# A change to a kernel

A Trainium2 kernel in raw Bass. Each change is traced through the code before it is run; then its result is given, and at the end why.

## The inputs

The reference program's inputs, by name, type and shape:

~~~text
x: float32 [8, 512, 512]
ctx_1024: float32 [8, 77, 512]
mask_BxS2_ik0: int32 [8, 77]
mask_BxS2_bk0: bool [8, 77]
L0_xattn_Wq: float32 [512, 512]
L0_xattn_bq: float32 [512]
L0_xattn_Wk: float32 [512, 512]
L0_xattn_bk: float32 [512]
L0_xattn_Wv: float32 [512, 512]
L0_xattn_bv: float32 [512]
L0_xattn_Wo: float32 [512, 512]
L0_xattn_bo: float32 [512]
L0_ffn_slot_init: float32 [64, 512]
L0_ffn_w1: float32 [1024, 256]
L0_ffn_b1: float32 [256]
L0_ffn_w2: float32 [256, 64]
L0_ffn_b2: float32 [64]
L0_ffn_tau: float32 [1]
L0_ffn_Wih: float32 [1536, 512]
L0_ffn_Whh: float32 [1536, 512]
L0_ffn_bih: float32 [1536]
L0_ffn_bhh: float32 [1536]
L0_ffn_wq: float32 [512, 128]
L0_ffn_bq: float32 [128]
L0_ffn_wk: float32 [512, 128]
L0_ffn_bk: float32 [128]
L0_ffn_wv: float32 [512, 512]
L0_ffn_bv: float32 [512]
L0_ffn_ln_g: float32 [512]
L0_ffn_ln_b: float32 [512]
L0_ffn_wvp: float32 [512, 512]
L0_ffn_bvp: float32 [512]
L0_ffn_wo: float32 [512, 512]
L0_ffn_bo: float32 [512]
L1_xattn_ln_x_g: float32 [512]
L1_xattn_ln_x_b: float32 [512]
L1_xattn_ln_l_g: float32 [512]
L1_xattn_ln_l_b: float32 [512]
L1_xattn_Wq: float32 [512, 1024]
L1_xattn_Wkv: float32 [512, 2048]
L1_xattn_Wout: float32 [1024, 512]
L1_xattn_ln_o_g: float32 [512]
L1_xattn_ln_o_b: float32 [512]
L1_ffn_Wg: float32 [8, 512]
L1_ffn_ln_scale: float32 [8, 512]
L1_ffn_ln_bias: float32 [8, 512]
L1_ffn_W1: float32 [8, 512, 128]
L1_ffn_b1: float32 [8, 128]
L1_ffn_W2: float32 [8, 128, 512]
L1_ffn_b2: float32 [8, 512]
~~~

## The kernel

This version passes the check below. Parts that the changes do not touch are left out, as marked.

~~~python
from contextlib import ExitStack
import numpy as np
import concourse.bass as bass
from concourse import mybir
F32 = mybir.dt.float32
F32R = mybir.dt.float32r
I32 = mybir.dt.int32
U32 = mybir.dt.uint32
ALU = mybir.AluOpType
ACT = mybir.ActivationFunctionType
AX = mybir.AxisListType.X
P = 128
EPS = 1e-5
# ... lines 14 to 16 left out
class Signal:
    def __init__(self, sem, orders):
        self.sem, self.known, self.order, self.same = sem, orders.get(sem.name), [], {}
        self.lead, self.reached = False, 0
        orders[sem.name] = self.order
    @property
    def per(self):
        return len(self.known) if self.known else 1
    def mark(self, *name):
        if name not in self.order and not self.lead:
            self.order.append(name)
        return self.sem, 1
    def start(self, engine):
        engine.sem_inc(self.sem, self.per)
    def due(self, engine, *name):
        if self.lead:
            self.lead_up(engine, *name)
    def lead_up(self, engine, *name):
        until = self.ordinal(name) - 1 if name else self.per
        if self.reached:
            engine.wait_ge(self.sem, self.reached)
        if until > self.reached:
            engine.sem_inc(self.sem, until - self.reached)
        self.reached = until + 1
# ... lines 41 to 46 left out
    def at(self, i, *name):
        return self.sem, i * self.per + (self.per + self.ordinal(name))
    def before(self, i, *name):
        return self.sem, i * self.per + self.ordinal(name)
# ... lines 51 to 53 left out
    def sb(self, name, shape, dt=F32):
        return self.ctx.enter_context(self.nc.sbuf_tensor(f"{self.name}_{name}", shape, dt))
    def ps(self, name, shape):
        return self.ctx.enter_context(self.nc.psum_tensor(f"{self.name}_{name}", shape, F32))
    def sem(self, name):
        return self.ctx.enter_context(self.nc.semaphore(f"{self.name}_{name}"))
    def steps(self, name):
        return Signal(self.sem(name), self.orders)
def wait_apart(engine, step, passed):
    engine.wait_ge(*step)
    engine.sem_inc(passed, 1)
def f32(ap):
    return ap.bitcast(F32)
# ... lines 67 to 81 left out
    def on_sync(sp, first=0, end=len(weights)):
# ... lines 83 to 99 left out
        self.tiles, self.units = tiles, units
# ... lines 101 to 106 left out
        return self.units[max(m for m in range(len(self.units)) if m % r == n % r)], True
def take(engine, banks, read, i, unit):
    last, earlier = banks.user_before(unit)
    for signal in read:
        if signal.has("read", *last):
            engine.wait_ge(*(signal.before if earlier else signal.at)(i, "read", *last))
def build_layer0(nc, orders, a, x1_s, alphaT_s, si_s):
    B, T, D = a["x"].shape
    SK = a["ctx_1024"].shape[1]
    SKP = SK + SK % 2
    C, NT = D // P, T // P
# ... lines 118 to 121 left out
    NS = a["L0_ffn_slot_init"].shape[0]
# ... lines 123 to 125 left out
    with ExitStack() as ctx:
        st = Stage(nc, ctx, "l0", orders)
        sb, sem = st.sb, st.sem
        pair = lambda name, shape: (sb(name + "_hi", shape, F32R), sb(name + "_lo", shape, F32R))
        ident = sb("ident", [P, P])
        minus_half = sb("minus_half", [P, NT])
        ones = sb("ones", [P, P])
# ... lines 133 to 144 left out
        x1 = sb("x1", [P, NT, D])
        cx = sb("cx", [SK, D])
# ... lines 147 to 149 left out
        stats = sb("stats", [P, NT, 6])
        mv = sb("mv", [P, NT, 2])
        ve = sb("ve", [P, NT])
        rstd = sb("rstd", [P, NT])
        xn = sb("xn", [P, NT, D])
        xT = pair("xT", [P, C, T])
        cT = pair("cT", [P, C, SKP])
# ... lines 157 to 177 left out
        aT = sb("aT", [NS, T])
# ... lines 179 to 182 left out
        setup = sem("setup")
        passed = sem("passed")
        small = sem("small")
# ... lines 186 to 190 left out
        pe_s, act_s, dve_s, pool_s = (st.steps(n) for n in ("products", "act", "dve", "rstd"))
# ... lines 192 to 197 left out
        rows = lambda w: w.rearrange("(c p) n -> p c n", p=P)
# ... lines 199 to 205 left out
        smalls = [(slots0, a["L0_ffn_slot_init"]), (w1s, rows(a["L0_ffn_w1"][D:2 * D, :])),
# ... lines 207 to 212 left out
        units = [("xT", c) for c in range(C)]
# ... lines 214 to 225 left out
        banks = Banks(bank, units)
        block = ctx.enter_context(nc.Block())
        @block.sync
        def _(sp):
# ... lines 230 to 235 left out
            def load_context(i, last=None):
                one = lambda ap: ap[bass.ds(i, 1)]
# ... lines 238 to 243 left out
            def store(i):
                one = lambda ap: ap[bass.ds(i, 1)]
# ... lines 246 to 267 left out
        def _(pool):
# ... lines 269 to 278 left out
            def invert(i, ln):
                wait_apart(pool, dve_s.at(i, ln, "var"), passed)
                pool_s.due(pool, ln, "ve")
                pool.tensor_scalar(ve[:, :], mv[:, :, 1], EPS, None, ALU.add).then_inc(*pool_s.mark(ln, "ve"))
                pool.wait_ge(*pool_s.at(i, ln, "ve"))
                pool_s.due(pool, ln, "rstd")
                pool.tensor_tensor(rstd[:, :], ve[:, :], minus_half[:, :], ALU.pow).then_inc(*pool_s.mark(ln, "rstd"))
# ... lines 286 to 293 left out
        def _(pe):
# ... lines 295 to 313 left out
            def project(out, w, m0, m1, x, n0, n1, chunks=C):
                for k in range(chunks):
                    last = product(pe, out, (w[0][:, k, m0:m1], w[1][:, k, m0:m1]),
# ... lines 317 to 426 left out
        def _(act):
# ... lines 428 to 457 left out
            with act.Fori(0, B) as i:
                hi = lambda *args, **kw: hi_of(i, *args, **kw)
# ... lines 460 to 509 left out
        def _(dve):
# ... lines 511 to 581 left out
            with dve.Fori(0, B) as i:
                lo = lambda *args: lo_of(i, *args)
                def normalise(src, ln, step):
                    dve.wait_ge(*step)
                    for t in range(NT):
                        dve.tensor_scalar(xn[:, t, :], src[:, t, :], mv[:, t, 0:1], rstd[:, t:t + 1],
                                          ALU.subtract, ALU.mult).then_inc(*dve_s.mark(ln, "xn", t))
                dve.wait_ge(*pe_s.before(i, "si"))
                dve.wait_ge(*dve_s.before(i, "ln1", "var"))
# ... lines 591 to 602 left out
                def softmax_end(c):
# ... lines 604 to 609 left out
                    dve.tensor_tensor(E[:, :, hs, :], E[:, :, hs, :], rs[:, :, hs].unsqueeze(3).to_broadcast([P, NT, HC, SK]),
                                      ALU.mult).then_inc(*dve_s.mark("probs", c))
# ... lines 612 to 632 left out
                for t in range(NT):
                    dve.wait_ge(*pe_s.at(i, "Wo", t))
                    dve.tensor_tensor(x1[:, t, :], banks["Wo", t][:, :], x[:, t, :], ALU.add).then_inc(*dve_s.mark("read", "Wo", t))
                    dve.wait_ge(*dve_s.at(i, "read", "Wo", t))
                    dve.tensor_tensor(x1[:, t, :], x1[:, t, :], bo_bc[:, :], ALU.add).then_inc(*dve_s.mark("res", t))
# ... lines 638 to 644 left out
                dve.wait_ge(*dve_s.at(i, "ln2", "var"))
# ... lines 646 to 658 left out
                wait_apart(dve, dve_s.at(i, "read", "L"), passed)
                for t in range(NT):
                    dve.max(top[:, t, :], L[:, t, :]).then_inc(*dve_s.mark("top", t))
                wait_apart(dve, dve_s.at(i, "top", NT - 1), passed)
# ... lines 663 to 670 left out
                dve.tensor_tensor(el[:, :, :], el[:, :, :], rest[:, :, :], ALU.mult).then_inc(*dve_s.mark("kept"))
# ... lines 672 to 676 left out
                dve.wait_ge(*pe_s.before(i, "si"))
# ... lines 678 to 681 left out
                dve.wait_ge(*pe_s.at(i, "aT"))
                dve.wait_ge(aT_out, i * 16 + 16)
                dve.tensor_copy(aT[:, :], banks["aT",][0:NS, :]).then_inc(*dve_s.mark("aT"))
                dve.wait_ge(*pe_s.at(i, "si"))
                dve.tensor_scalar(den[:, :], banks["den",][0:NS, 0:1], 1e-8, None, ALU.add).then_inc(*dve_s.mark("read", "den"))
# ... lines 687 to 690 left out
                dve.tensor_scalar(si[:, :], banks["si",][0:NS, :], den[:, :], None, ALU.mult).then_inc(*dve_s.mark("si"))
def vdiag(tile, C, HC, p, hd, sk):
    return tile[0:sk, :, :].rearrange("k c (h w) -> k c h w", h=HC)[:, :, :, 0:hd]
def build_slots(nc, orders, a, si_s, vo_s):
    B = si_s.shape[0]
    NS, D = a["L0_ffn_slot_init"].shape
    DQ = a["L0_ffn_wq"].shape[1]
    C = D // P
    BS = B * NS
    NP = BS // P
    SCALE = float(DQ) ** -0.5
    with ExitStack() as ctx:
        st = Stage(nc, ctx, "sl", orders)
        sb, sem = st.sb, st.sem
        ident = sb("ident", [P, P])
        minus_half = sb("minus_half", [P, NP])
# ... lines 707 to 725 left out
        stats, mv = sb("stats", [P, NP, 6]), sb("mv", [P, NP, 2])
        rstd = sb("rstd", [P, NP])
        yT = siT
        svT = SnT
        vo = y
        bank = [st.ps(f"bank{n}", [P, 512]) for n in range(8)]
        setup, small, si_in, out = sem("setup"), sem("small"), sem("si_in"), sem("out")
        w_in = {n: sem(n + "_in") for n in ("WihT", "WhhT", "wqk", "wv", "wvp", "wo")}
        pe_s, act_s, dve_s, pool_s = (st.steps(n) for n in ("products", "act", "dve", "rstd"))
        rows = lambda w: w.rearrange("(c p) n -> p c n", p=P)
        units = [("siT", c) for c in range(C)] + [("gh", n) for n in range(3)]
# ... lines 737 to 741 left out
        banks = Banks(bank, units)
# ... lines 743 to 760 left out
        smalls = [(S0T[:, :, :], rows(a["slot_init_T"])), (bih[:, :], a["L0_ffn_bih"]), (bhh[:, :], a["L0_ffn_bhh"]),
# ... lines 762 to 766 left out
        def _(sp):
            sp.dma_start(si[:, :, :], si_s.rearrange("(j b) s d -> (b s) j d", j=NP)).then_inc(si_in, 16)
            sp.dma_start(WhhT[:, :, :], rows(a["Whh_T"])).then_inc(w_in["WhhT"], 16)
            sp.dma_start(WihT[:, :, :], rows(a["Wih_T"])).then_inc(w_in["WihT"], 16)
            sp.dma_start(wq[:, :, :], rows(a["L0_ffn_wq"])).then_inc(w_in["wqk"], 16)
            sp.dma_start(wk[:, :, :], rows(a["L0_ffn_wk"])).then_inc(w_in["wqk"], 16)
            for n, t in (("wv", wv), ("wvp", wvp), ("wo", wo)):
                sp.dma_start(t[:, :, :], rows(a["L0_ffn_" + n])).then_inc(w_in[n], 16)
            for j in range(NP):
                sp.wait_ge(*dve_s.at(0, "vo", j))
                sp.dma_start(vo_s[2 * j:2 * j + 2].rearrange("b s d -> (b s) d"), vo[:, j, :]).then_inc(out, 16)
            sp.wait_ge(out, 16 * NP)
        @block.gpsimd
        def _(pool):
            pool.sem_inc(pool_s.sem, pool_s.per)
            make_identity(pool, ident, setup)
            pool.memset(minus_half[:, :], -0.5).then_inc(setup, 1)
            pool.memset(A[:, :, :], 0.0).then_inc(setup, 1)
            pool.wait_ge(*dve_s.at(0, "var"))
            pool.tensor_scalar(rstd[:, :], mv[:, :, 1], EPS, None, ALU.add).then_inc(*pool_s.mark("ve"))
            pool.wait_ge(*pool_s.at(0, "ve"))
            pool.tensor_tensor(rstd[:, :], rstd[:, :], minus_half[:, :], ALU.pow).then_inc(*pool_s.mark("rstd"))
        @block.tensor
        def _(pe):
            pe.sem_inc(pe_s.sem, pe_s.per)
            pe.wait_ge(setup, 4)
            pe.wait_ge(si_in, 16)
            def unit(*name):
                if banks.user_before(name)[1] is False:
                    take(pe, banks, (act_s, dve_s), 0, name)
                return banks[name]
            def matmuls(out, w, m0, m1, x, n0, n1):
                for k in range(C):
                    last = pe.matmul(out, w[:, k, m0:m1], x[:, k, n0:n1], start=(k == 0), stop=(k == C - 1))
                return last
            for c in range(C):
                ps = unit("siT", c)
                for j in range(NP):
                    m = pe.transpose(ps[:, j * P:(j + 1) * P], si[:, j, c * P:(c + 1) * P], ident[:, :])
                m.then_inc(*pe_s.mark("siT", c))
            pe.wait_ge(small, 16 * len(smalls))
            pe.wait_ge(w_in["WhhT"], 16)
            for n in range(3):
                ps = unit("gh", n)
                for c in range(C):
                    m = matmuls(ps[:, c * NS:(c + 1) * NS], WhhT, n * D + c * P, n * D + (c + 1) * P, S0T, 0, NS)
# ... lines 813 to 828 left out
            for j in range(NP):
# ... lines 830 to 835 left out
                pe.transpose(ps[:, 0:P], A[:, j, :], ident[:, :]).then_inc(*pe_s.mark("AT", j))
                ps = unit("y", j)
                pe.wait_ge(*dve_s.at(0, "AT", j))
                for c in range(C):
                    cols = slice(c * P, (c + 1) * P)
                    pe.matmul(ps[:, cols], AT[:, j, :], v[:, j, cols], start=True, stop=False)
                    m = pe.matmul(ps[:, cols], SnT[:, c, j * P:(j + 1) * P], ident[:, :], start=False, stop=True)
                m.then_inc(*pe_s.mark("y", j))
            for c in range(C):
                ps = unit("yT", c)
                for j in range(NP):
                    pe.wait_ge(*dve_s.at(0, "yn", j))
                    m = pe.transpose(ps[:, j * P:(j + 1) * P], y[:, j, c * P:(c + 1) * P], ident[:, :])
# ... lines 849 to 856 left out
            for j in range(NP):
                ps = unit("vo", j)
                matmuls(ps[:, :], svT, j * P, (j + 1) * P, wo, 0, D).then_inc(*pe_s.mark("vo", j))
        @block.scalar
        def _(act):
            act.sem_inc(act_s.sem, act_s.per)
            for dst, src in smalls:
                act.dma_start(dst, src).then_inc(small, 16)
            act.wait_ge(small, 16 * len(smalls))
# ... lines 866 to 874 left out
            for j in range(NP):
                act.wait_ge(*dve_s.at(0, "amx", j))
                for b in range(2):
                    s = slice(b * NS, (b + 1) * NS)
# ... lines 879 to 881 left out
        def _(dve):
            dve.sem_inc(dve_s.sem, dve_s.per)
            dve.wait_ge(setup, 4)
            dve.wait_ge(small, 16 * len(smalls))
            def copy(name, dst, *bias):
                dve.wait_ge(*pe_s.at(0, *name))
                if bias:
                    m = dve.tensor_scalar(dst, banks[name][:, :], bias[0], None, ALU.add)
# ... lines 890 to 894 left out
            dve.tensor_tensor(bhh[:, 0:2 * C], bhh[:, 0:2 * C], bih[:, 0:2 * C], ALU.add).then_inc(*dve_s.mark("b"))
            dve.wait_ge(*dve_s.at(0, "b"))
            for n in range(3):
                dve.wait_ge(*pe_s.at(0, "gh", n))
                for c in range(C):
                    g = n * C + c
                    dve.tensor_scalar(gh[:, g, :], banks["gh", n][:, c * NS:(c + 1) * NS], bhh[:, g:g + 1], None, ALU.add)\
                       .then_inc(*dve_s.mark("gh", n, c))
            dve.wait_ge(*dve_s.at(0, "gh", 2, C - 1))
            by_batch = lambda t: t.rearrange("p (b s) -> p b s", b=B)
            same = lambda t: t.unsqueeze(1).to_broadcast([P, B, NS])
            for c in range(C):
# ... lines 907 to 911 left out
                dve.tensor_tensor(r, gi[0], same(gh[:, c, :]), ALU.add).then_inc(*dve_s.mark("r in", c))
                dve.wait_ge(*pe_s.at(0, "gi", c, 1))
                dve.tensor_tensor(z, gi[1], same(gh[:, C + c, :]), ALU.add).then_inc(*dve_s.mark("z in", c))
                dve.wait_ge(*act_s.at(0, "r", c))
                dve.tensor_tensor(r, r, same(gh[:, 2 * C + c, :]), ALU.mult).then_inc(*dve_s.mark("r*h", c))
                dve.wait_ge(*dve_s.at(0, "r*h", c))
                dve.wait_ge(*pe_s.at(0, "gi", c, 2))
                dve.tensor_tensor(n, gi[2], r, ALU.add).then_inc(*dve_s.mark("n in", c))
# ... lines 920 to 922 left out
                dve.tensor_tensor(r, r, z, ALU.mult).then_inc(*dve_s.mark("z*", c))
                dve.wait_ge(*dve_s.at(0, "z*", c))
                dve.tensor_tensor(by_batch(SnT[:, c, :]), r, n, ALU.add).then_inc(*dve_s.mark("S", c))
            copy(("q",), qT[:, :], bq[:, 0:1])
            copy(("k",), kT[:, :], bk[:, 0:1])
            for j in range(NP):
                copy(("v", j), v[:, j, :])
            for j in range(NP):
                dve.wait_ge(*pe_s.at(0, "A", j))
                for b in range(2):
                    s = slice(b * NS, (b + 1) * NS)
                    m = dve.reduce_max(amx[s, j:j + 1], banks["A", j][s, s], AX)
                m.then_inc(*dve_s.mark("max", j))
                dve.wait_ge(*dve_s.at(0, "max", j))
                dve.tensor_scalar(amx[:, j:j + 1], amx[:, j:j + 1], -SCALE, None, ALU.mult).then_inc(*dve_s.mark("amx", j))
                dve.wait_ge(*act_s.at(0, "A", j, 1))
                dve.reciprocal(asum[:, j:j + 1], asum[:, j:j + 1]).then_inc(*dve_s.mark("rsum", j))
                dve.wait_ge(*dve_s.at(0, "rsum", j))
                dve.tensor_scalar(A[:, j, :], A[:, j, :], asum[:, j:j + 1], None, ALU.mult).then_inc(*dve_s.mark("A", j))
                copy(("AT", j), AT[:, j, :])
                dve.wait_ge(*pe_s.at(0, "y", j))
                dve.tensor_tensor(y[:, j, :], banks["y", j][:, :], bv_bc[:, :], ALU.add).then_inc(*dve_s.mark("y+bv", j))
                dve.wait_ge(*dve_s.at(0, "y+bv", j))
                dve.bn_stats(stats[:, j, :], y[:, j, :]).then_inc(*dve_s.mark("stats", j))
                dve.wait_ge(*dve_s.at(0, "stats", j))
                m = dve.bn_aggr(mv[:, j, :], stats[:, j, :])
            m.then_inc(*dve_s.mark("var"))
            dve.wait_ge(*dve_s.at(0, "var"))
            dve.wait_ge(*pool_s.at(0, "rstd"))
            for j in range(NP):
                dve.tensor_scalar(y[:, j, :], y[:, j, :], mv[:, j, 0:1], rstd[:, j:j + 1], ALU.subtract, ALU.mult)\
                   .then_inc(*dve_s.mark("normed", j))
                dve.wait_ge(*dve_s.at(0, "normed", j))
                dve.tensor_tensor(y[:, j, :], y[:, j, :], g_bc[:, :], ALU.mult).then_inc(*dve_s.mark("*g", j))
                dve.wait_ge(*dve_s.at(0, "*g", j))
                dve.tensor_tensor(y[:, j, :], y[:, j, :], b_bc[:, :], ALU.add).then_inc(*dve_s.mark("yn", j))
            for c in range(C):
                copy(("yT", c), yT[:, c, :])
            for c in range(C):
                copy(("sv", c), svT[:, c, :], bvp[:, c:c + 1])
            for j in range(NP):
                copy(("vo", j), vo[:, j, :])
def build_latents(nc, orders, a, x1_s, alphaT_s, vo_s, x2_s, z_s):
    B, T, D = x1_s.shape
    SK = a["ctx_1024"].shape[1]
    Z = z_s[0].shape[3]
    C, NT = D // P, T // P
    NS = vo_s.shape[1]
    NL = NT + 1
    with ExitStack() as ctx:
        st = Stage(nc, ctx, "la", orders)
        sb, sem = st.sb, st.sem
# ... lines 975 to 985 stand in the diff
        full = two("full", [P, C, Z])
        z_hi, z_lo = two("z_hi", [P, C, Z], F32R), two("z_lo", [P, C, Z], F32R)
        bank = [st.ps(f"bank{n}", [P, 512]) for n in range(8)]
        setup, small = sem("setup"), sem("small")
        passed = sem("passed")
        ins = [{n: sem(f"{n}_in{m}") for n in ("x1", "aT", "vo", "cx")} for m in range(2)]
        x2_out, z_out = [sem(f"x2_out{m}") for m in range(2)], [sem(f"z_out{m}") for m in range(2)]
# ... lines 993 to 999 stand in the diff
                dve_s.alias(("read", "x2", m, t), ("x2", m, t))
# ... lines 1001 to 1082 stand in the diff
                                       scale=gain["l"][0][:, c:c + 1], bias=gain["l"][1][:, c:c + 1])\
                           .then_inc(*act_s.mark("full", m, c))
                    act.wait_ge(*pe_s.at(i, "cT", m))
                    for c in range(C):
# ... lines 1087 to 1133 stand in the diff
                           .then_inc(*dve_s.mark("lo", m, c))
class Claims:
    def __init__(self, name, orders):
        self.known, self.order = orders.get(name), []
        orders[name] = self.order
    def before(self, bank, unit):
        self.order.append((bank, unit))
        if not self.known:
            return unit, True
        n = len(self.order) - 1
        earlier = [u for b, u in self.known[:n] if b == bank]
        if earlier:
            return earlier[-1], False
        return [u for b, u in self.known if b == bank][-1], True
def build_perceiver(nc, orders, a, z_s, o_s):
    B = z_s[0].shape[0]
    C, Z = z_s[0].shape[2], z_s[0].shape[3]
    INNER = a["L1_xattn_Wq"].shape[1]
    SK = a["ctx_1024"].shape[1]
    T = a["x"].shape[1]
    SKP = Z - T
    NK = T + SK
    NT = T // P
    HD, H = 64, INNER // 64
    NPAIR = H // 2
    NC = NT + 1
    QH = 4
    SCALE = HD ** -0.5
    MASKED = 2.0 ** 126
    KEYS = [P] * NT + [SK]
    with ExitStack() as ctx:
        st = Stage(nc, ctx, "pa", orders)
        sb, sem = st.sb, st.sem
        two = lambda name, shape, dt=F32: [sb(f"{name}{n}", shape, dt) for n in range(2)]
        pair = lambda name, shape: (sb(name + "_hi", shape, F32R), sb(name + "_lo", shape, F32R))
        ident = sb("ident", [P, P])
        one_row = sb("one_row", [1, P])
        ones = sb("ones", [1, P], F32R)
        mask_words = sb("mask_words", [1, B * SK // 4], I32)
        mask_u = mask_words[:, :].bitcast(mybir.dt.uint8)
        mrow = sb("mrow", [1, B, SKP], F32R)
        z = pair("z", [P, C, Z])
        Wq = pair("Wq", [P, C, INNER])
        Wkv = pair("Wkv", [P, C, 2 * INNER])
        U = [two(f"U{m}", [P, T], F32R) for m in range(2)]
        Uc = two("Uc", [P, NPAIR, SKP], F32R)
        Qh = [two(f"Qh{m}", [P, T], F32R) for m in range(2)]
        Ql = [two(f"Ql{m}", [P, T], F32R) for m in range(2)]
        V = two("V", [P, NC, QH, P], F32R)
        Pr = two("Pr", [P, NT, NK + 1])
# ... lines 1184 to 1191 left out
        setup, mask_in, consts = sem("setup"), sem("mask_in"), sem("consts")
# ... lines 1193 to 1195 left out
        pe_s, act_s, dve_s = (st.steps(n) for n in ("products", "act", "dve"))
# ... lines 1197 to 1199 left out
        rows = lambda w: w.rearrange("(c p) n -> p c n", p=P)
        weights = []
        half = lambda w, n: w[:, :, n * 512:(n + 1) * 512]
        for name, tile, n in (("Wq", Wq, 0), ("Wkv", Wkv, 0), ("Wkv", Wkv, 1), ("Wkv", Wkv, 2), ("Wq", Wq, 1), ("Wkv", Wkv, 3)):
            weights.append((half(rows(a["L1_xattn_" + name]), n), half(tile[0], n), half(tile[1], n)))
# ... lines 1205 to 1213 left out
        lead = [("Q", 0), ("Kr", 0), ("Kc", 0), ("Kr", 1), ("Kc", 1), ("K", 0), ("V", 0, 0), ("V", 0, 2)]
# ... lines 1215 to 1220 left out
        begins.update(zip((60, 62, 63, 64, 65, 66, 68, 70), lead))
# ... lines 1222 to 1224 left out
        for n in range((H + 2) * NT + 1):
            h, t = divmod(n, NT)
            for kind, units in (("rsum", scored(n - 1)), ("norm", scored(n - 1)), ("least", scored(n))):
                dve_work += [(kind,) + u for u in units if kind != "norm" or u[1] not in ON_ACT]
# ... lines 1229 to 1258 left out
        def wait(engine, signal, i, earlier, *name):
            engine.wait_ge(*(signal.before if earlier else signal.at)(i, *name))
        block = ctx.enter_context(nc.Block())
        @block.sync
        def _(sp):
            sp.dma_start(mask_words[:, :], a["mask_BxS2_bk0"]).then_inc(mask_in, 16)
            w_sync(sp, 0, for_lead)
            def load(i):
                for n in range(2):
                    sp.dma_start(f32(z[n][:, :, :]), z_s[n][bass.ds(i, 1)].rearrange("b p c z -> p (b c) z")).then_inc(z_in, 16)
            def duplicate(i, p):
                m = p % 2
                sp.wait_ge(*act_s.at(i, "hi", "Q", p, 0))
                sp.dma_start(f32(Qh[m][0][HD:P, :]), f32(Qh[m][0][0:HD, :])).then_inc(dup[m], 16)
                sp.wait_ge(*act_s.at(i, "hi", "Q", p, 1))
                sp.dma_start(f32(Qh[m][1][0:HD, :]), f32(Qh[m][1][HD:P, :])).then_inc(dup[m], 16)
            def one_round(i, coming):
# ... lines 1276 to 1278 left out
                load(coming)
                duplicate(i, 0)
            load(0)
            w_sync(sp, for_lead, len(weights))
            duplicate(-1, 0)
            with sp.Fori(0, B - 1) as i:
                one_round(i, i + 1)
            one_round(B - 1, B - 1)
            sp.wait_ge(dup[0], 32 * (B * NPAIR // 2 + 1))
        @block.gpsimd
        def _(pool):
            make_identity(pool, ident, setup)
# ... lines 1291 to 1297 left out
        def _(pe):
# ... lines 1299 to 1301 left out
            def claim(i, u, b):
                last, earlier = claims.before(b, u)
                for s in (act_s, dve_s):
                    if s.has("read", *last):
                        wait(pe, s, i, earlier, "read", *last)
                return bank[b] if b in bank else S[int(b[1])]
            def project(u, part):
                ps, kind = bank[bank_of(u)], u[0]
                if kind == "Kr":
                    for k in part:
                        last = product(pe, ps[0:SK, :], [x[:, k, T:T + SK] for x in z],
                                       [w[:, k, u[1] * T:(u[1] + 1) * T] for w in Wkv], k == 0, k == C - 1)
                elif kind == "Kc":
                    for n in range(NPAIR // 2):
                        last = pe.transpose(ps[:, n * SKP:n * SKP + SK], low_or_keys[:, n * P:(n + 1) * P], ident[0:SK, 0:SK])
                elif kind in ("Q", "K"):
                    for k in part:
                        last = product(pe, ps[:, :], [w[:, k, u[1] * P:(u[1] + 1) * P] for w in (Wq if kind == "Q" else Wkv)],
                                       [x[:, k, 0:T] for x in z], k == 0, k == C - 1)
                else:
# ... lines 1322 to 1324 left out
                    for k in range(C):
                        last = product(pe, out, [x[:, k, j * P:j * P + KEYS[j]] for x in z],
                                       [w[:, k, n0:n0 + QH * HD] for w in Wkv], k == 0, k == C - 1)
                if part == parts(u)[-1]:
                    last.then_inc(*pe_s.mark(*u))
            pe_s.lead = True
            pe.wait_ge(z_in, 32)
            for n, u in enumerate(lead):
                if n:
                    pe.wait_ge(*(act_s if u[0] == "Kc" else dve_s).at(-1, "read", *lead[n - 1]))
                pe_s.lead_up(pe, *u)
                for part in parts(u):
                    project(u, part)
            pe_s.lead_up(pe)
            pe_s.lead = False
            w_cut(pe)
            with pe.Fori(0, B) as i:
                for u in work:
                    kind = u[0]
                    if kind == "X":
                        _, unit, part = u
                        if part == parts(unit)[0]:
                            if unit == lead[0]:
# ... lines 1348 to 1350 left out
                    elif kind == "S":
                        _, h, t = u
                        p, x = h // 2, h % 2
                        if t == 0 and x == 0:
# ... lines 1355 to 1357 left out
                            else:
                                pe.wait_ge(*dve_s.before(i, "read", "K", 0))
# ... lines 1360 to 1392 left out
        def _(act):
            act.sem_inc(o_out, 16)
# ... lines 1395 to 1432 left out
            with act.Fori(0, B) as i:
                def store(p):
                    act.wait_ge(*dve_s.at(i, "O", 2 * p + 1))
                    act.dma_start(o_s[bass.ds(i, 1), p].rearrange("b p t -> (b p) t"), O[:, :]).then_inc(o_out, 16)
# ... lines 1437 to 1462 left out
            act.wait_ge(o_out, 16 * (B * NPAIR + 1))
        @block.vector
        def _(dve):
            dve.wait_ge(setup, 10)
            dve.tensor_copy(ones[:, :], one_row[:, :]).then_inc(consts, 1)
            dve.wait_ge(mask_in, 16)
            dve.tensor_scalar(mrow[:, :, 0:SK], mask_u.rearrange("o (b s) -> o b s", b=B), 1.0, -MASKED,
                              ALU.subtract, ALU.mult).then_inc(consts, 1)
# ... lines 1471 to 1473 left out
            def read(i, u):
# ... lines 1475 to 1477 left out
                if kind == "V":
                    dve.wait_ge(*act_s.at(i, "hi", *u))
# ... lines 1480 to 1484 left out
                for x in range(2):
                    r, o = slice(x * HD, (x + 1) * HD), slice((1 - x) * HD, (2 - x) * HD)
                    name = ("read", *u) if x else ("lo", *u)
                    dve.wait_ge(*act_s.at(i, "hi", *u, x))
# ... lines 1489 to 1494 left out
                    elif kind == "Q":
                        dve.scalar_tensor_tensor(Ql[u[1] % 2][x][r, :], ps[r, :], -SCALE, f32(Qh[u[1] % 2][x][r, :]),
                                                 ALU.mult, ALU.subtract).then_inc(*dve_s.mark(*name))
# ... lines 1498 to 1506 left out
            with dve.Fori(0, B) as i:
                def normalise(h, t):
                    dve.wait_ge(*dve_s.at(i, "rsum", h, t))
                    p = Pr[h % 2][:, t, 0:NK]
                    dve.tensor_scalar(p, p, rs[:, h % 2, t:t + 1], None, ALU.mult).then_inc(*dve_s.mark("probs", h, t))
# ... lines 1512 to 1539 left out
def build_experts(nc, orders, a, o_s, x2_s, out):
    B, T, D = a["x"].shape
    C, NT = D // P, T // P
    K = a["L1_xattn_Wout"].shape[0] // P
    E, _, HE = a["L1_ffn_W1"].shape
    GROUPS = (range(0, NT // 2), range(NT // 2, NT))
    with ExitStack() as ctx:
        st = Stage(nc, ctx, "ex", orders)
        sb, sem = st.sb, st.sem
        pair = lambda name, shape: (sb(name + "_hi", shape, F32R), sb(name + "_lo", shape, F32R))
        ident = sb("ident", [P, P])
        eight = sb("eight", [P, E])
        minus_half = sb("minus_half", [P, NT])
# ... lines 1553 to 1567 left out
        stats, mv = sb("stats", [P, NT, 6]), sb("mv", [P, NT, 2])
        ve, rstd = sb("ve", [P, NT]), sb("rstd", [P, NT])
# ... lines 1570 to 1584 left out
        setup, small, w1_in, b2_in = sem("setup"), sem("small"), sem("w1_in"), sem("b2_in")
        passed = sem("passed")
# ... lines 1587 to 1589 left out
        pe_s, act_s, dve_s, pool_s = (st.steps(n) for n in ("products", "act", "dve", "pool"))
# ... lines 1591 to 1595 left out
        rows = lambda w: w.rearrange("(c p) n -> p c n", p=P)
# ... lines 1597 to 1610 left out
        smalls = [(gain[:, :], a["L1_ffn_ln_scale"]), (shift[:, :], a["L1_ffn_ln_bias"]), (b1[:, :], a["L1_ffn_b1"]),
# ... lines 1612 to 1614 left out
        one = lambda ap, i: ap[bass.ds(i, 1)].rearrange("b (t p) d -> p (b t) d", p=P)
# ... lines 1616 to 1661 left out
                        pool.tensor_scalar(ve[:, s], mv[:, s, 1], scale, eps, ALU.mult, ALU.add).then_inc(*pool_s.mark(ln, "ve", n))
                        pool.wait_ge(*pool_s.at(i, ln, "ve", n))
                        pool.tensor_tensor(rstd[:, s], ve[:, s], minus_half[:, s], ALU.pow).then_inc(*pool_s.mark(ln, "rstd", n))
        @block.tensor
        def _(pe):
# ... lines 1667 to 1678 left out
            with pe.Fori(0, B) as i:
                def claim(ps, b, *u):
                    last, earlier = claims.before(b, u)
# ... lines 1682 to 1870 left out
                dve.tensor_copy(LT[:, :], bank["C"][0:E, :]).then_inc(*dve_s.mark("read", "LT"))
                dve.wait_ge(*pe_s.at(i, "L"))
                dve.tensor_copy(L[:, :, :], bank["D"][:, 0:NT * E].rearrange("p (t e) -> p t e", e=E)).then_inc(*dve_s.mark("read", "L"))
# ... lines 1874 to 1885 left out
                dve.tensor_copy(hotT[:, :], bank["D"][0:E, :]).then_inc(*dve_s.mark("hotT"))
# ... lines 1887 to 1914 left out
def two_layers(nc, orders, a, out):
    B, T, D = a["x"].shape
    SK = a["ctx_1024"].shape[1]
    NS = a["L0_ffn_slot_init"].shape[0]
    INNER = a["L1_xattn_Wq"].shape[1]
    Z = T + SK + SK % 2
    def scratch(name, *shape):
        return nc.dram_tensor(name, shape, F32, kind="Internal").ap()
    x1_s, x2_s = scratch("x1_s", B, T, D), scratch("x2_s", B, T, D)
    alphaT_s = scratch("alphaT_s", B, NS, T)
    si_s, vo_s = scratch("si_s", B, NS, D), scratch("vo_s", B, NS, D)
    z_s = [scratch(f"z{n}_s", B, P, D // P, Z) for n in range(2)]
# ... lines 1927 to 1957 left out
~~~

## The check

Each version is built for the chip and then run in the instruction-level simulator with its race detector on. The run must end, and the outputs must be finite and agree with the reference within bounds. A version can fail by a data race, a semaphore race, a deadlock, NaN or inf, wrong values, a read of memory that it has not written, or a refusal by the build. The simulator fills memory that was never written with NaN and refuses most reads of bytes that still belong to an earlier tile. The race detector takes semaphore waits and drains, with what follows from them, as order. Queue order serves between TensorE's matmuls and transposes, except in the row-tile case below; on another engine it does not order a compute instruction's write after an earlier compute instruction's read, whatever the distance. It also counts as data races, when nothing orders them, two engines on one PSUM bank and 32-partition quadrant, reads included; two matmuls from different row tiles of one tiling mode into one bank and quadrant; and two Pool instructions in which different Q7 cores both read or both write the same 16 partitions, the cores being counted from each operand's start partition. A wait on an engine's compute instruction covers its earlier compute instructions. Most reads of SBUF or PSUM bytes last written under another tensor's name are refused, padding included.

## Change 1, to the kernel above

~~~diff
--- before.py
+++ after.py
@@ -975,11 +975,9 @@
         two = lambda name, shape, dt=F32: [sb(f"{name}{n}", shape, dt) for n in range(2)]
         ident = sb("ident", [P, P])
         minus_half = sb("minus_half", [P, NL])
-        ones = sb("ones", [1, P])
-        bo = sb("bo", [1, D])
         gain = {n: (sb(n + "g", [P, C]), sb(n + "b", [P, C])) for n in ("x", "l")}
         x1, x2 = two("x1", [P, NT, D]), two("x2", [P, NT, D])
-        aT, vo, cx = two("aT", [NS, T]), two("vo", [NS, D]), two("cx", [SK, D])
+        aT, vo, cx = two("aT", [NS + 1, T]), two("vo", [NS + 1, D]), two("cx", [SK, D])
         stats, mv = two("stats", [P, NL, 6]), two("mv", [P, NL, 2])
         ve, rstd = two("ve", [P, NL]), two("rstd", [P, NL])
         xn, cn = two("xn", [P, NT, D]), two("cn", [SK, D])
@@ -993,7 +991,7 @@
         pe_s, act_s, dve_s, pool_s = (st.steps(n) for n in ("products", "act", "dve", "rstd"))
         units = []
         for m in range(2):
-            units += [("x2", m, t) for t in range(NT)] + [("zT", m, c) for c in range(C)] + [("cT", m)]
+            units += [("x2", 1 - m, t) for t in range(NT)] + [("zT", m, c) for c in range(C)] + [("cT", m)]
         banks = Banks(bank, units)
         for m in range(2):
             for t in range(NT):
@@ -1001,82 +999,108 @@
             for c in range(C):
                 act_s.alias(("read", "zT", m, c), ("full", m, c))
             act_s.alias(("read", "cT", m), ("full", m, C, C - 1))
-        smalls = [(bo[:, :], a["L0_ffn_bo"].rearrange("(o n) -> o n", o=1))]
+        bo = a["L0_ffn_bo"].rearrange("(o n) -> o n", o=1)
+        smalls = [(vo[m][NS:NS + 1, :], bo) for m in range(2)]
         for n in gain:
             smalls += [(gain[n][0][:, :], a[f"L1_xattn_ln_{n}_g"]), (gain[n][1][:, :], a[f"L1_xattn_ln_{n}_b"])]
         PAIRS = B // 2
+        SETUP = 9
+        def earlier(signal, i, m, *name):
+            return signal.at(i, *name) if m else signal.before(i, *name)
+        def arrived(i, m, load):
+            return ins[m][load], i * 16 + (16 if m else 32)
         block = ctx.enter_context(nc.Block())
         @block.sync
         def _(sp):
+            def load(b, m, used=None):
+                one = lambda ap: ap[bass.ds(b, 1)]
+                if used is not None:
+                    sp.wait_ge(*earlier(dve_s, used, m, "x2", m, NT - 1))
+                sp.dma_start(x1[m][:, :, :], one(x1_s).rearrange("b (t p) d -> p (b t) d", p=P)).then_inc(ins[m]["x1"], 16)
+                sp.dma_start(aT[m][0:NS, :], one(alphaT_s).rearrange("b s t -> (b s) t")).then_inc(ins[m]["aT"], 16)
+                sp.dma_start(vo[m][0:NS, :], one(vo_s).rearrange("b s d -> (b s) d")).then_inc(ins[m]["vo"], 16)
+                if used is not None:
+                    sp.wait_ge(*dve_s.at(used, "cn", m))
+                sp.dma_start(cx[m][:, :], one(a["ctx_1024"]).rearrange("b s d -> (b s) d")).then_inc(ins[m]["cx"], 16)
+            load(0, 0)
             for dst, src in smalls:
                 sp.dma_start(dst, src).then_inc(small, 16)
-            with sp.Fori(0, PAIRS) as i:
+            load(1, 1)
+            with sp.Fori(0, PAIRS - 1) as i:
                 for m in range(2):
-                    one = lambda ap: ap[bass.ds(2 * i + m, 1)]
-                    sp.wait_ge(*dve_s.before(i, "x2", m, NT - 1))
-                    sp.dma_start(x1[m][:, :, :], one(x1_s).rearrange("b (t p) d -> p (b t) d", p=P)).then_inc(ins[m]["x1"], 16)
-                    sp.dma_start(aT[m][:, :], one(alphaT_s).rearrange("b s t -> (b s) t")).then_inc(ins[m]["aT"], 16)
-                    sp.dma_start(vo[m][:, :], one(vo_s).rearrange("b s d -> (b s) d")).then_inc(ins[m]["vo"], 16)
-                    sp.wait_ge(*dve_s.before(i, "cn", m))
-                    sp.dma_start(cx[m][:, :], one(a["ctx_1024"]).rearrange("b s d -> (b s) d")).then_inc(ins[m]["cx"], 16)
+                    load(2 * i + m + 2, m, i)
+            load(B - 2, 0, PAIRS - 1)
         @block.gpsimd
         def _(pool):
-            pool.sem_inc(pool_s.sem, pool_s.per)
             make_identity(pool, ident, setup)
             pool.memset(minus_half[:, :], -0.5).then_inc(setup, 1)
-            pool.memset(ones[:, :], 1.0).then_inc(setup, 1)
             for m in range(2):
                 pool.memset(mv[m][:, :, :], 1.0).then_inc(setup, 1)
+            for m in range(2):
                 pool.memset(full[m][:, :, :], 0.0).then_inc(setup, 1)
+            def invert(i, m):
+                wait_apart(pool, dve_s.at(i, "var", m), passed)
+                pool_s.due(pool, "ve", m)
+                pool.tensor_scalar(ve[m][:, 0:NT], mv[m][:, 0:NT, 1], 1.0 + EPS, EPS * EPS, ALU.mult, ALU.add)\
+                    .then_inc(*pool_s.mark("ve", m))
+                pool_s.due(pool, "vc", m)
+                pool.tensor_scalar(ve[m][:, NT:NL], mv[m][:, NT:NL, 1], EPS, None, ALU.add).then_inc(*pool_s.mark("vc", m))
+                pool.wait_ge(*pool_s.at(i, "vc", m))
+                pool_s.due(pool, "rstd", m)
+                pool.tensor_tensor(rstd[m][:, :], ve[m][:, :], minus_half[:, :], ALU.pow).then_inc(*pool_s.mark("rstd", m))
+            pool_s.lead = True
+            invert(-1, 0)
+            pool_s.lead_up(pool)
+            pool_s.lead = False
             with pool.Fori(0, PAIRS) as i:
                 for m in range(2):
-                    wait_apart(pool, dve_s.at(i, "var", m), passed)
-                    pool.tensor_scalar(ve[m][:, 0:NT], mv[m][:, 0:NT, 1], 1.0 + EPS, EPS * EPS, ALU.mult, ALU.add)\
-                        .then_inc(*pool_s.mark("ve", m))
-                    pool.tensor_scalar(ve[m][:, NT:NL], mv[m][:, NT:NL, 1], EPS, None, ALU.add).then_inc(*pool_s.mark("vc", m))
-                    pool.wait_ge(*pool_s.at(i, "vc", m))
-                    pool.tensor_tensor(rstd[m][:, :], ve[m][:, :], minus_half[:, :], ALU.pow).then_inc(*pool_s.mark("rstd", m))
+                    invert(i, 1 - m)
         @block.tensor
         def _(pe):
-            pe.sem_inc(pe_s.sem, pe_s.per)
-            pe.wait_ge(setup, 8)
+            def read_out(i, m):
+                pe.wait_ge(*arrived(i, m, "aT"))
+                pe.wait_ge(*arrived(i, m, "vo"))
+                for t in range(NT):
+                    if not pe_s.lead:
+                        take(pe, banks, (act_s, dve_s), i, ("x2", m, t))
+                    pe_s.due(pe, "x2", m, t)
+                    pe.matmul(banks["x2", m, t][:, :], aT[m][:, t * P:(t + 1) * P], vo[m][:, :], start=True, stop=True)\
+                      .then_inc(*pe_s.mark("x2", m, t))
+            pe.wait_ge(setup, SETUP)
             pe.wait_ge(small, 16 * len(smalls))
+            pe_s.lead = True
+            read_out(-1, 0)
+            pe_s.lead_up(pe)
+            pe_s.lead = False
             with pe.Fori(0, PAIRS) as i:
-                def unit(*name):
-                    take(pe, banks, (act_s, dve_s), i, name)
-                    return banks[name]
                 for m in range(2):
-                    pe.wait_ge(ins[m]["aT"], i * 16 + 16)
-                    pe.wait_ge(ins[m]["vo"], i * 16 + 16)
-                    for t in range(NT):
-                        ps = unit("x2", m, t)
-                        pe.matmul(ps[:, :], ones[:, :], bo[:, :], start=True, stop=False)
-                        pe.matmul(ps[:, :], aT[m][:, t * P:(t + 1) * P], vo[m][:, :], start=False, stop=True)\
-                          .then_inc(*pe_s.mark("x2", m, t))
+                    read_out(i, 1 - m)
                     for c in range(C):
-                        ps = unit("zT", m, c)
+                        take(pe, banks, (act_s, dve_s), i, ("zT", m, c))
                         for t in range(NT):
                             if c == 0:
                                 pe.wait_ge(*dve_s.at(i, "xn", m, t))
-                            tr = pe.transpose(ps[:, t * P:(t + 1) * P], xn[m][:, t, c * P:(c + 1) * P], ident[:, :])
+                            tr = pe.transpose(banks["zT", m, c][:, t * P:(t + 1) * P], xn[m][:, t, c * P:(c + 1) * P], ident[:, :])
                         tr.then_inc(*pe_s.mark("zT", m, c))
-                    ps = unit("cT", m)
+                    take(pe, banks, (act_s, dve_s), i, ("cT", m))
                     pe.wait_ge(*dve_s.at(i, "cn", m))
                     for c in range(C):
-                        tr = pe.transpose(ps[:, c * SK:(c + 1) * SK], cn[m][:, c * P:(c + 1) * P], ident[0:SK, 0:SK])
+                        tr = pe.transpose(banks["cT", m][:, c * SK:(c + 1) * SK], cn[m][:, c * P:(c + 1) * P], ident[0:SK, 0:SK])
                     tr.then_inc(*pe_s.mark("cT", m))
         @block.scalar
         def _(act):
-            act.sem_inc(act_s.sem, act_s.per)
+            act_s.start(act)
             for m in range(2):
                 act.sem_inc(x2_out[m], 16)
                 act.sem_inc(z_out[m], 32)
             act.wait_ge(small, 16 * len(smalls))
-            act.wait_ge(setup, 8)
+            act.wait_ge(setup, SETUP)
             with act.Fori(0, PAIRS) as i:
                 for m in range(2):
+                    one = lambda ap: ap[bass.ds(2 * i + m, 1)]
+                    act.wait_ge(*earlier(dve_s, i, m, "x2", m, NT - 1))
+                    act.dma_start(one(x2_s).rearrange("b (t p) d -> p (b t) d", p=P), x2[m][:, :, :]).then_inc(x2_out[m], 16)
                     act.wait_ge(*dve_s.before(i, "lo", m, C - 1))
-                    act.wait_ge(z_out[m], i * 32 + 32)
                     for c in range(C):
                         act.wait_ge(*pe_s.at(i, "zT", m, c))
                         act.activation(full[m][:, c, 0:T], banks["zT", m, c][:, :], ACT.Identity,
@@ -1087,47 +1111,59 @@
                         act.activation(full[m][:, c, T:T + SK], banks["cT", m][:, c * SK:(c + 1) * SK], ACT.Identity,
                                        scale=gain["x"][0][:, c:c + 1], bias=gain["x"][1][:, c:c + 1])\
                            .then_inc(*act_s.mark("full", m, C, c))
+                    act.wait_ge(z_out[m], i * 32 + 32)
                     for c in range(C):
-                        act.wait_ge(*act_s.at(i, "full", m, C, C - 1))
+                        act.wait_ge(*act_s.at(i, "full", m, C, c))
                         act.activation(z_hi[m][:, c, :], full[m][:, c, :], ACT.Copy).then_inc(*act_s.mark("hi", m, c))
-                    act.wait_ge(*dve_s.at(i, "x2", m, NT - 1))
-                    act.dma_start(x2_s[bass.ds(2 * i + m, 1)].rearrange("b (t p) d -> p (b t) d", p=P), x2[m][:, :, :])\
-                       .then_inc(x2_out[m], 16)
+                    act.wait_ge(*act_s.at(i, "hi", m, C - 1))
+                    act.dma_start(one(z_s[0]).rearrange("b p c z -> p (b c) z"), f32(z_hi[m][:, :, :])).then_inc(z_out[m], 16)
                     act.wait_ge(*dve_s.at(i, "lo", m, C - 1))
-                    act.dma_start(z_s[0][bass.ds(2 * i + m, 1)].rearrange("b p c z -> p (b c) z"), f32(z_hi[m][:, :, :])).then_inc(z_out[m], 16)
-                    act.dma_start(z_s[1][bass.ds(2 * i + m, 1)].rearrange("b p c z -> p (b c) z"), f32(z_lo[m][:, :, :])).then_inc(z_out[m], 16)
+                    act.dma_start(one(z_s[1]).rearrange("b p c z -> p (b c) z"), f32(z_lo[m][:, :, :])).then_inc(z_out[m], 16)
             for m in range(2):
                 act.wait_ge(x2_out[m], 16 * (PAIRS + 1))
                 act.wait_ge(z_out[m], 32 * (PAIRS + 1))
         @block.vector
         def _(dve):
-            dve.sem_inc(dve_s.sem, dve_s.per)
-            dve.wait_ge(setup, 8)
+            for m in range(2):
+                dve.memset(aT[m][NS:NS + 1, :], 1.0).then_inc(setup, 1)
+            dve.wait_ge(setup, SETUP)
+            def add_and_measure(i, m):
+                dve.wait_ge(*arrived(i, m, "x1"))
+                if not dve_s.lead:
+                    dve.wait_ge(x2_out[m], i * 16 + (16 if m else 32))
+                dve.wait_ge(*arrived(i, m, "cx"))
+                dve_s.due(dve, "stats", m, NT)
+                dve.bn_stats(stats[m][0:SK, NT, :], cx[m][:, :]).then_inc(*dve_s.mark("stats", m, NT))
+                for t in range(NT):
+                    dve.wait_ge(*pe_s.at(i, "x2", m, t))
+                    dve_s.due(dve, "x2", m, t)
+                    dve.tensor_tensor(x2[m][:, t, :], banks["x2", m, t][:, :], x1[m][:, t, :], ALU.add)\
+                       .then_inc(*dve_s.mark("x2", m, t))
+                for t in range(NT):
+                    dve.wait_ge(*dve_s.at(i, "x2", m, t))
+                    dve_s.due(dve, "stats", m, t)
+                    dve.bn_stats(stats[m][:, t, :], x2[m][:, t, :]).then_inc(*dve_s.mark("stats", m, t))
+                wait_apart(dve, dve_s.at(i, "stats", m, NT - 1), passed)
+                dve_s.due(dve, "var", m)
+                for t in range(NL):
+                    rows = slice(0, SK if t == NT else P)
+                    last = dve.bn_aggr(mv[m][rows, t, :], stats[m][rows, t, :])
+                last.then_inc(*dve_s.mark("var", m))
+            dve_s.lead = True
+            add_and_measure(-1, 0)
+            dve_s.lead_up(dve)
+            dve_s.lead = False
             with dve.Fori(0, PAIRS) as i:
                 for m in range(2):
-                    dve.wait_ge(ins[m]["x1"], i * 16 + 16)
-                    dve.wait_ge(x2_out[m], i * 16 + 16)
-                    for t in range(NT):
-                        dve.wait_ge(*pe_s.at(i, "x2", m, t))
-                        dve.tensor_tensor(x2[m][:, t, :], banks["x2", m, t][:, :], x1[m][:, t, :], ALU.add)\
-                           .then_inc(*dve_s.mark("x2", m, t))
-                        dve.wait_ge(*dve_s.at(i, "x2", m, t))
-                        dve.bn_stats(stats[m][:, t, :], x2[m][:, t, :]).then_inc(*dve_s.mark("stats", m, t))
-                    dve.wait_ge(ins[m]["cx"], i * 16 + 16)
-                    dve.bn_stats(stats[m][0:SK, NT, :], cx[m][:, :]).then_inc(*dve_s.mark("stats", m, NT))
-                    wait_apart(dve, dve_s.at(i, "stats", m, NT), passed)
-                    for t in range(NL):
-                        rows = slice(0, SK if t == NT else P)
-                        last = dve.bn_aggr(mv[m][rows, t, :], stats[m][rows, t, :])
-                    last.then_inc(*dve_s.mark("var", m))
-                    dve.wait_ge(*dve_s.at(i, "var", m))
-                    dve.wait_ge(*pool_s.at(i, "rstd", m))
+                    dve.wait_ge(*earlier(dve_s, i, m, "var", m))
+                    dve.wait_ge(*earlier(pool_s, i, m, "rstd", m))
                     dve.wait_ge(*pe_s.before(i, "cT", m))
                     for t in range(NT):
                         dve.tensor_scalar(xn[m][:, t, :], x2[m][:, t, :], mv[m][:, t, 0:1], rstd[m][:, t:t + 1],
                                           ALU.subtract, ALU.mult).then_inc(*dve_s.mark("xn", m, t))
                     dve.tensor_scalar(cn[m][:, :], cx[m][:, :], mv[m][0:SK, NT, 0:1], rstd[m][0:SK, NT:NL],
                                       ALU.subtract, ALU.mult).then_inc(*dve_s.mark("cn", m))
+                    add_and_measure(i, 1 - m)
                     for c in range(C):
                         dve.wait_ge(*act_s.at(i, "hi", m, c))
                         dve.tensor_tensor(z_lo[m][:, c, :], full[m][:, c, :], f32(z_hi[m][:, c, :]), ALU.subtract)\
~~~

### Trace

**Step 1. The hunks in order.**
- Tiles: `ones` and `bo` go. `aT` and `vo` grow by one partition, to `[NS + 1, ...]`.
- Units: the `x2` units become `("x2", 1 - m, t)` ahead of `zT` and `cT` of `m`.
- `smalls`: `bo` is sent to row NS of both `vo` tiles, six DMAs in all. New are `SETUP = 9`, `earlier` and `arrived`.
- Sync: a `load` helper, two loads ahead, a loop of PAIRS - 1 trips, and one closing dummy load.
- Pool: the `ones` memset goes. `invert` runs once with i = -1, then on `1 - m`.
- PE: `read_out` holds one matmul per t. It has a lead pass for m = 0, then `read_out(i, 1 - m)`.
- ACT: the x2 store moves first, the `z_out` wait moves behind the `full` writes, and the hi store is issued earlier.
- DVE: memsets of the `aT` row, `add_and_measure` with a lead pass, and `xn`/`cn` ahead of the other half's x2.

**Step 2. Sizes.** `matmuls(ps[:, :], svT, ..., wo, 0, D)` fills `[P, 512]`, so D = 512 and C = 4. `activation(full[m][:, c, 0:T], banks["zT", m, c][:, :]` gives T = 512 and NT = 4. The slots stage places two batches in 128 partitions with slices of NS, so NS = 64.

**Step 3. Are the new rows legal and written?** `dve.memset(aT[m][NS:NS + 1, :], 1.0)` starts at partition 64, a quadrant start. Row 64 of `vo` comes from the small DMAs, and PE waits for `16 * len(smalls)` = 96. Later loads write only `0:NS`. The matmul contracts 65 rows with start and stop both true. The bias is then 1.0 × bo, so the sum is the same up to rounding.

**Step 4. Does `setup` reach 9?** The slots stage waits for 4 with two memsets, so `make_identity` gives 2. Here the count is 2 + 1 + 2 + 2 on Pool plus 2 on DVE = 9. The old count was 2 + 1 + 1 + 4 = 8, which agrees with the old constant.

**Step 5. Do the load counts match?** `arrived(-1, 0)` gives 16, the first load. At trip 0, m = 1 asks 16 (`load(1, 1)`) and m = 0 asks 32 (batch 2, loaded in sync's trip 0). At trip PAIRS - 1, m = 0 asks 16·(PAIRS + 1). There are 1 + (PAIRS - 1) + 1 loads of half 0, the last being `load(B - 2, 0, PAIRS - 1)`. Half 1 gets PAIRS loads and is asked for 16·PAIRS. Reloading `x1`, `aT` and `vo` waits for x2 of that half, and `cx` waits for `cn`. The old contents are therefore consumed, and no semaphore has two loads in flight.

**Step 6. Does the lead counting hold?** `at(-1, name)` is the ordinal. `lead_up` waits for the value reached, then adds the skipped steps, and the closing call brings the sum to `per`. DVE's lead order (stats NT, x2, stats, var of half 0) follows the order of the loop. Each own increment comes after a wait on the preceding mark, so no wait can be met by competing increments.

**Step 7. SBUF reuse in the new order.** Is `x2[0]` overwritten in trip i while its store or normalisation reads it? DVE waits for `x2_out[0]` ≥ 16i + 32, which is the initial 16 plus i + 1 stores. The `xn` reads are covered too: `lo` of half 0 waits for ACT `hi`, which follows the transposes. For half 1 the count 16i + 16 covers the store of trip i - 1. `z_hi` is written behind `z_out` ≥ 32i + 32, and `z_lo` follows `hi`. `rstd` and `ve` alternate through `var` and `rstd`. These places close.

**Step 8. PSUM bank assignment.** There are 18 units: n = 0–3 x2(1,t), 4–7 zT(0,c), 8 cT(0), 9–12 x2(0,t), 13–16 zT(1,c), 17 cT(1). The index formula of `Banks` is largely left out. The printed line `max(m for m in range(len(self.units)) if m % r == n % r)` shows residues, with eight banks supplied. So x2(1,1) uses residue 1, x2(0,0) is 9 and also residue 1, and cT(1) is 17 and also residue 1. Units x2(0,0..3) lie in banks 1, 2, 3 and 4.

**Step 9. Steady trips.** Before x2(1,1) of trip i, bank 1 had x2(0,0), then cT(1), both in trip i - 1. The wrap returns cT(1). `take` waits for `act_s.before(i, "read", "cT", 1)`, the last reader. Bank 2 wraps to x2(0,1), bank 3 to x2(0,2), and bank 4 (zT(0,0)) to x2(0,3), all on `dve_s`. This closes for i ≥ 1.

**Step 10. Trip 0 behind the lead pass.** The lead issues x2(0,0) into bank 1, but cT(1) has not run. Who orders the next writer after DVE's read of x2(0,0)?
- PE runs `pe_s.lead_up(pe)`, which waits only for its own matmuls.
- `read_out(0, 1)` waits for `ins[1]` aT and vo, 16 each. `load(1, 1)` has `used=None`, so sync waited for nothing from DVE.
- x2(1,0) takes bank 0 and waits for ACT's read of zT(1,3) with `before(0)`.
- x2(1,1) takes bank 1 and waits for `act_s.before(0, "read", "cT", 1)`, an ordinal no greater than `per`. `act_s.start(act)` supplied `per` at once, before any DVE work.

The first DVE wait is at x2(1,2), for x2(0,1), after the matmul in bank 1 has been issued. DVE meanwhile waits for x1 and cx, does `bn_stats`, then reads `banks["x2", 0, 0]` in all four quadrants. Nothing orders the PE write of x2(1,1) after that read. The Trainium skill's PSUM page makes PE writing while DVE reads one bank and quadrant a collision, and the overwrite could also replace the data.

**Step 11. Could another chain close it?** `pe_s.due` adds nothing outside the lead. The `setup` wait precedes all of this on DVE. ACT's `before` value needs no DVE result. The old code had no lead, so its first trip found every bank unused. No printed line closes it.

**Step 12. Deadlock in the rest.** DVE's trip 0 needs x2(1,t), which PE issues before the transposes. PE's cT(0) needs DVE's read of x2(1,0), which waits for no transpose. Sync's load of batch 2 needs cn(0), which comes earlier. No cycle appears.

**Step 13. Weighing.** The one fault is the unordered reuse of bank 1 between the lead's x2(0,0) and trip 0's x2(1,1). The detector looks for missing order, so it should be reported whatever the timing. The remaining doubt is the unseen bank index formula. The forecast is a data race on PSUM.

Verdict before the run: it fails with a data race (chance of passing: 8 in 100).

### Result

The version failed with a semaphore race.

~~~text
SemaphoreRace: Pool (I-2573) waits for semaphore $137 la_setup >= 1, which can be met by Pool (I-2569) (incremented it to 1) and also by DVE (I-2951) (incremented it to 2), DVE (I-2952) (incremented it to 3): on hardware the wait may pass after either.
~~~

## Trying a fix

The message concerns `setup` of the latents stage. Pool (I-2573) waits there for at least 1, meant for its own I-2569, likely inside `make_identity`, whose body is not printed. DVE I-2951 and I-2952 are the two added `aT` memsets, which increment the same semaphore behind no wait, so either may satisfy Pool's wait early. Step 4 counted the total of 9 but not this order. If DVE's increments stay on this semaphore, they must come after Pool's wait, or after the increment that it counts. Pool supplies 2 + 1 + 2 + 2 = 7, so a DVE wait for `SETUP - 2` orders them and leaves the total at 9; Pool memsets at partition 64 would invite the core hazard. No other printed setup semaphore has this slip. Step 10's unordered reuse of bank 1 stands too, and needs PE to wait for DVE's lead mark ("x2", 0, 0).

~~~diff
--- before.py
+++ after.py
@@ -1072,4 +1072,5 @@
             read_out(-1, 0)
             pe_s.lead_up(pe)
+            pe.wait_ge(*dve_s.at(-1, "x2", 0, 0))
             pe_s.lead = False
             with pe.Fori(0, PAIRS) as i:
@@ -1126,4 +1127,6 @@
         def _(dve):
             for m in range(2):
+                if m == 0:
+                    dve.wait_ge(setup, SETUP - 2)
                 dve.memset(aT[m][NS:NS + 1, :], 1.0).then_inc(setup, 1)
             dve.wait_ge(setup, SETUP)
~~~

DVE's increments now follow all seven of Pool's, and hence Pool's wait for 1; waits for 9 still count everything. PE's new wait orders x2(1,1) after DVE's read of x2(0,0). DVE's lead needs only half 0's loads and the four matmuls already issued, so no cycle appears. Banks 2 to 4 already wait on DVE marks. The remaining doubt is the left-out bank formula and any fault hidden in the reordered pipeline, so a pass is likely but not sure. Chance of passing: 77 in 100.

The patched version passed the check.

The run confirms that both waits together pass the check; neither hunk was tested alone, so the bank wait is not proven needed, and the patched version was not run on a chip. The patch cures the reported fault. It gives up the overlap of DVE's memsets with Pool's setup, which a separate semaphore would keep. The argument against a cycle left out `dve.wait_ge(setup, SETUP)`, which precedes DVE's lead. It holds all the same, because PE passes its own wait for that count before it issues the lead matmuls.

## Why change 1 failed

The rule that decides the case comes from the check and the message: a wait must not be open to different increments. An increment that the wait does not count is safe when it is ordered after that wait, or after the increments that the wait counted. Before the change, every printed increment of this `setup` was Pool's, so no other engine could meet the wait.

The harm on a chip is unclear. Pool could start its next instruction before its own earlier one completes. The Trainium skill's GPSIMD page describes stale reads where a different core wrote the partitions in the preceding Pool instruction, and the operands of the helper are not printed.

The trace in hindsight. Step 4 went wrong. It added "2 + 1 + 2 + 2 on Pool plus 2 on DVE = 9" and closed on the total. That assumed every wait on `setup` asks for the full 9. It never asked who waits for less, although its own figure of 2 increments inside `make_identity` left room for a chain of Pool instructions on that one semaphore. Step 6 examined competing increments only for the step signals. Step 13 was therefore wrong to call the reuse of bank 1 the one fault, and its forecast of a data race on PSUM named another fault than the one reported.

The fault of step 10 rests on a bank index taken from one residue line. The failing run did not report it, and the patched version orders PE after DVE's read of x2(0,0), so it cannot show that fault. A version with the setup repair alone was not run, so the runs do not settle whether step 10 was right.

To carry over. When a change makes a second engine increment a setup semaphore, check every wait on it for a partial count, including waits inside helpers that receive the semaphore, and do not stop at the final total. A partial wait is still safe if the new increments are ordered after it, or after the increments that it counts.
